# A change to a kernel

A Trainium2 kernel in raw Bass. Each change is traced through the code before it is run; then its result is given, and at the end why.

## The inputs

The reference program's inputs, by name, type and shape:

~~~text
L0_attn_a_x: float32 [16, 512, 128]
L0_attn_a_W_in: float32 [128, 512]
L0_attn_a_conv_w: float32 [4, 1, 256]
L0_attn_a_conv_b: float32 [256]
L0_attn_a_W_x: float32 [256, 96]
L0_attn_a_W_dt: float32 [64, 256]
L0_attn_a_b_dt: float32 [256]
L0_attn_a_A_log: float32 [256, 16]
L0_attn_a_D: float32 [256]
L0_attn_a_W_out: float32 [256, 128]
L0_attn_b_Wq: float32 [256, 128]
L0_attn_b_Wk: float32 [256, 128]
L0_attn_b_Wv: float32 [512, 128]
L0_attn_b_Wa: float32 [8, 128]
L0_attn_b_A_log: float32 [8]
L0_attn_b_dt_bias: float32 [8]
L0_attn_b_q_conv_w: float32 [256, 1, 4]
L0_attn_b_k_conv_w: float32 [256, 1, 4]
L0_attn_b_v_conv_w: float32 [512, 1, 4]
L0_attn_b_Wg: float32 [512, 128]
L0_attn_b_Wo: float32 [128, 512]
L0_attn_b_o_norm_w: float32 [64]
L0_ffn_gamma1: float32 [128]
L0_ffn_Wq: float32 [128, 128]
L0_ffn_bq: float32 [128]
L0_ffn_Wdown: float32 [128, 64]
L0_ffn_bdown: float32 [64]
L0_ffn_Wup: float32 [64, 256]
L0_ffn_bup: float32 [256]
L0_ffn_Wo: float32 [128, 128]
L0_ffn_bo: float32 [128]
L0_ffn_gamma2: float32 [128]
L0_ffn_Wg: float32 [128, 8]
L0_ffn_bg: float32 [8]
L0_ffn_We: float32 [8, 128, 128]
~~~

## The kernel

This version passes the check below. Parts that the changes do not touch are left out, as marked.

~~~python
import concourse.bass as bass
from concourse import mybir
from contextlib import ExitStack, contextmanager
F32 = mybir.dt.float32
BF16 = mybir.dt.bfloat16
ALU = mybir.AluOpType
ACT = mybir.ActivationFunctionType
AXX = mybir.AxisListType.X
P = 128
B = 16
T = 512
DM = 128
NT = T // P
# ... lines 14 to 21 left out
HD = DM // FH
LAT = 64
EX = 8
RMS_EPS = 1e-6
RH = 8
# ... lines 27 to 44 left out
    def count(self, per=1, k=None):
        return self.i * (2 * per) + self.c * per + (per if k is None else k)
# ... lines 47 to 50 left out
class Chain:
# ... lines 52 to 59 left out
    def end(self):
        assert self.n == self.per, self.n
def alloc(nc, ctx, tag=""):
    def sb(name, shape, dt=F32):
        return ctx.enter_context(nc.sbuf_tensor(tag + name, shape, dt))
# ... lines 65 to 77 left out
    for tb in range(NT):
        last = nc.vector.bn_stats(stats[:, tb, :], src[:, tb, :])
    link(last)
    nc.vector.memset(stats[:, NT, :], 0.0)
    for tb in range(NT):
        last = nc.vector.bn_aggr(mv[:, tb, :], stats[:, tb, :])
# ... lines 84 to 87 left out
    for tb in range(NT):
        last = nc.vector.tensor_scalar(dst[:, tb, :], src[:, tb, :], mv[:, tb, 0:1], rstd[:, tb:tb + 1],
                                       ALU.subtract, ALU.mult)
# ... lines 91 to 101 left out
    last = Batch(0, B - 1)
# ... lines 103 to 119 left out
def state_space(nc, x_in, x_out, w):
# ... lines 121 to 124 left out
    with layer_scope(nc) as ctx:
        sb, sem = alloc(nc, ctx)
# ... lines 127 to 137 left out
        w_out = sb("ss_w_out", [P, CT, DM])
        ident = sb("ss_ident", [P, P])
        pick = sb("ss_pick", [96, 2 * ST, P], BF16)
        xt, xc = sb("ss_xt", [P, 2, NT, DM]), sb("ss_xc", [P, 2, NT, DM])
        xn, z = sb("ss_xn", [P, NT, DM]), sb("ss_z", [P, NT, DM])
# ... lines 143 to 155 left out
        ps = ctx.enter_context(nc.psum_tensor("ss_ps", [P, 8, 512], F32))
# ... lines 157 to 168 left out
        y_ready, yT_ready, out_ps, xn_ready, stored = sem("ss_y_ready"), sem("ss_yT_ready"), sem("ss_out_ps"), sem("ss_xn_ready"), sem("ss_stored")
# ... lines 170 to 175 left out
        def _(sp):
            def load(n):
                sp.dma_start(xt[:, n.slot, :, :], rows(x_in, n.index())).then_inc(x_loaded[n.slot], 16)
            def store(n):
                sp.wait_ge(xn_ready, n.count())
                sp.dma_start(rows(x_out, n.index()), xn[:, :, :]).then_inc(stored, 16)
# ... lines 182 to 184 left out
            sp.sem_inc(stored, 16)
# ... lines 186 to 198 left out
            sp.wait_ge(stored, B * 16 + 16)
        @block.gpsimd
        def _(pool):
            link = Chain(pool, pool_step)
            link(pool.memset(ident[:, :], 0.0))
            diagonal(pool, link, ident[:, :], 0, [[-1, P]])
# ... lines 205 to 274 left out
        def _(dve):
# ... lines 276 to 290 left out
            def scans(mid, n):
                if n == 0:
                    inflow(mid, 0)
                for k in range(n * CT, (n + 1) * CT):
# ... lines 295 to 299 left out
                    nc.vector.tensor_tensor_scan(state[:, k % RS, :], dA[:, k % RA, :], dBu[:, k % RB, :], 0.0,
                                                 ALU.mult, ALU.add).then_inc(scan_done, 1)
            def finish(post, n):
                if n == 2:
                    dve.wait_ge(y_acc, post.count(NK))
                    for ct in range(CT):
                        last = nc.vector.scalar_tensor_tensor(out=y[:, ct, :], in0=h[:, post.slot, ct, :], scalar=d_skip[:, ct:ct + 1],
                                                              in1=ps[:, Y0 + ct, :], op0=ALU.mult, op1=ALU.add)
# ... lines 308 to 310 left out
                if n == 15:
                    dve.wait_ge(out_ps, post.count())
                    dve.wait_ge(xc_ready, post.count())
                    dve.wait_ge(stored, post.count(16))
                    nc.vector.tensor_tensor(xn[:, :, :], xc[:, post.slot, :, :],
                                            ps[:, EVEN, :].rearrange("p (n d) -> p n d", n=NT), ALU.add).then_inc(xn_ready, 1)
            def statistics(pre):
# ... lines 318 to 321 left out
                nc.vector.tensor_scalar(var[:, :], mv[:, :, 1], LN_EPS, None, ALU.add).then_inc(var_ready, 1)
            def prepare(pre, n):
# ... lines 324 to 327 left out
                if n == 6:
                    for ct in range(CT):
                        dve.wait_ge(h_sig, pre.count(CT, ct + 1))
                        nc.vector.scalar_tensor_tensor(out=h[:, pre.slot, ct, :], in0=ps[:, EVEN + ct, :], scalar=conv_b[:, ct:ct + 1],
                                                       in1=sig[:, ct, :], op0=ALU.add, op1=ALU.mult).then_inc(h_ready, 1)
# ... lines 333 to 350 left out
                if n == 15:
                    dve.wait_ge(ln_ready, pre.count())
                    nc.vector.scalar_tensor_tensor(out=dt[:, pre.slot, :, :], in0=u[:, :, :], scalar=0.0, in1=e[:, :, :],
                                                   op0=ALU.max, op1=ALU.add).then_inc(dt_ready, 1)
# ... lines 355 to 357 left out
                    link.end()
# ... lines 359 to 370 left out
        def _(pe):
# ... lines 372 to 374 left out
            def add_state(mid, n):
                for ct in range(CT):
                    k = n * CT + ct
                    pe.wait_ge(prod_ready, mid.count(NK, k + 1))
                    nc.tensor.matmul(ps[:, Y0 + ct, :], ident[:, :], prod[:, k % RP, :],
                                     start=(n == 0), stop=(n == ST - 1)).then_inc(y_acc, 1)
            def rows_and_sums(post, mid, n):
# ... lines 382 to 391 left out
                for summed in range(n - LAG, n - LAG + 1) if n < ST - 1 else range(ST - 1 - LAG, ST - LEFT):
                    if summed >= 0:
                        add_state(mid, summed)
# ... lines 395 to 402 left out
                        for ct in range(CT):
                            last = nc.tensor.matmul(ps[:, EVEN, tb * P:(tb + 1) * P], yT[:, ct, tb * P:(tb + 1) * P],
                                                    w_out[:, ct, :], start=(ct == 0), stop=(ct == CT - 1))
                    last.then_inc(out_ps, 1)
            def convolution(ct, taps):
                for tap in taps:
                    last = nc.tensor.matmul(ps[:, EVEN + ct, :], w_tap[:, tap, ct * P:(ct + 1) * P],
                                            zT[:, tap:tap + T], start=(tap == 0), stop=(tap == TAPS - 1))
                return last
            def prepare(mid, pre, n):
                if n == 1:
                    pe.wait_ge(z_ready, pre.count())
                    if mid:
                        pe.wait_ge(u_ready, mid.count(CT))
                    for tb in range(NT):
                        last = nc.tensor.transpose(ps[:, ODD, tb * P:(tb + 1) * P], z[:, tb, :], ident[:, :])
                    last.then_inc(zT_ps, 1)
                if n == 2:
                    pe.wait_ge(zT_ready, pre.count())
                    convolution(0, (0, 1))
                if n == 3:
                    convolution(0, (2, 3)).then_inc(h_ps, 1)
                if n == 4:
                    convolution(1, (0, 1))
                if n == 5:
                    convolution(1, (2, 3)).then_inc(h_ps, 1)
                if n == 7:
                    for ct in range(CT):
                        pe.wait_ge(h_ready, pre.count(CT, ct + 1))
                        nc.tensor.matmul(ps[:, EVEN + ct, :], w_in[:, CH + ct * P:CH + (ct + 1) * P],
                                         zT[:, PAD:PAD + T], start=True, stop=True).then_inc(gate_ps, 1)
                if n == 9:
                    pe.wait_ge(gate_ready, pre.count(CT))
                    for ct in range(CT):
                        last = nc.tensor.matmul(ps[0:RK, EVEN, :], w_x[:, ct, 0:RK], h[:, pre.slot, ct, :],
                                                start=(ct == 0), stop=(ct == CT - 1))
                    last.then_inc(ts_ps, 1)
                if n == 10:
                    for ct in range(CT):
                        last = nc.tensor.matmul(ps[0:96, ODD, :], w_bc[:, ct, :, :].rearrange("p r n -> p (r n)"),
                                                h[:, pre.slot, ct, :], start=(ct == 0), stop=(ct == CT - 1))
                    last.then_inc(bc_ps, 1)
                if n in (11, 12):
                    ct = n - 11
                    pe.wait_ge(ts_ready, pre.count())
                    if ct == 1:
                        pe.wait_ge(bc_ready, pre.count())
                    nc.tensor.matmul(ps[:, EVEN + ct, :], w_dt[:, ct * P:(ct + 1) * P], ts[:, :],
                                     start=True, stop=True).then_inc(dt_ps, 1)
            def body(post, mid, pre):
                for n in range(ST):
                    if mid:
                        rows_and_sums(post, mid, n)
                    if post:
                        finish(post, pre, n)
                    if pre:
                        prepare(mid, pre, n)
            pipelined(pe, body)
def feed_forward(nc, tag, x_in, x_out, w):
    SCALE = 1.0 / float(HD) ** 0.5
    S0, EX0, TURN, WIDE, KV0 = 0, 2, 4, 5, 6
    HE = EX // 2
    with layer_scope(nc) as ctx:
        sb, sem = alloc(nc, ctx, tag)
        ident = sb("ident", [P, P])
        wq, wdown = sb("wq", [P, DM]), sb("wdown", [P, LAT])
        wup = sb("wup", [LAT, 2 * DM])
        wo, wg, we = sb("wo", [P, DM]), sb("wg", [P, EX]), sb("we", [P, EX, DM])
        g1, g2, bdown = sb("g1", [P, 1]), sb("g2", [P, 1]), sb("bdown", [LAT, 1])
        b_q, b_up, bo, bg = sb("b_q", [P, DM]), sb("b_up", [P, 2 * DM]), sb("bo", [P, DM]), sb("bg", [P, EX])
        minus_half = sb("minus_half", [P, NT])
        xt, xc, z, zb = sb("xt", [P, 2, NT, DM]), sb("xc", [P, 2, NT, DM]), sb("z", [P, NT, DM]), sb("zb", [P, 2, NT, DM])
        stats, mv, stats2, mv2 = sb("stats", [P, NT + 1, 6]), sb("mv", [P, NT, 2]), sb("stats2", [P, NT + 1, 6]), sb("mv2", [P, NT, 2])
        var, rstd, ms, r1 = sb("var", [P, NT]), sb("rstd", [P, NT]), sb("ms", [P, NT]), sb("r1", [P, NT])
        ms2, r2 = sb("ms2", [P, NT]), sb("r2", [P, NT])
        hn, hT, down = sb("hn", [P, NT, DM]), sb("hT", [P, T]), sb("down", [LAT, T])
        q, kk, v = sb("q", [P, NT, DM]), sb("k", [P, NT, DM]), sb("v", [P, 2, NT, DM])
        qk = sb("qk", [P, 2, HD, FH * FH])
        pv = sb("pv", [P, 2, FH, DM])
        top, s, tot = sb("top", [P, NT, FH]), sb("s", [P, NT, FH, FH]), sb("tot", [P, NT, FH])
# ... lines 483 to 489 stand in the diff
        x_loaded = [sem("x_loaded0"), sem("x_loaded1")]
        xc_ready, var_ready, rstd_ready, z_ready = sem("xc_ready"), sem("var_ready"), sem("rstd_ready"), sem("z_ready")
        ms_ready, r1_ready, h_ready, zb_ready = sem("ms_ready"), sem("r1_ready"), sem("h_ready"), sem("zb_ready")
        hT_ps, hT_ready, qd_ps, down_ready, kv_ps, qkv_ready = sem("hT_ps"), sem("hT_ready"), sem("qd_ps"), sem("down_ready"), sem("kv_ps"), sem("qkv_ready")
        qk_ready, s_ps, s_ready, p_ready, pv_ready = sem("qk_ready"), sem("s_ps"), sem("s_ready"), sem("p_ready"), sem("pv_ready")
        o_done, attn_ready, attnT_ps, attnT_ready = sem("o_done"), sem("attn_ready"), sem("attnT_ps"), sem("attnT_ready")
        wo_ps, ms2_ready, r2_ready, xr_ready = sem("wo_ps"), sem("ms2_ready"), sem("r2_ready"), sem("xr_ready")
        h2_ready, h2T_ps, h2T_ready, lg_ps, lg_ready, eg_ready = sem("h2_ready"), sem("h2T_ps"), sem("h2T_ready"), sem("lg_ps"), sem("lg_ready"), sem("eg_ready")
        gates_ready, ex_ps, mixed, summed, xn_ready, stored = sem("gates_ready"), sem("ex_ps"), sem("mixed"), sem("summed"), sem("xn_ready"), sem("stored")
        block = ctx.enter_context(nc.Block())
        loads = [(wq[:, :], w["Wq"]), (wdown[:, :], w["Wdown"]), (wup[:, :], w["Wup"]), (wo[:, :], w["Wo"]),
                 (wg[:, :], w["Wg"]), (we[:, :, :], w["We"].rearrange("e d f -> d e f")),
                 (g1[:, :], w["gamma1"]), (g2[:, :], w["gamma2"]), (bdown[:, :], w["bdown"]),
                 (b_q[:, :], bc(w["bq"], P, DM)), (b_up[:, :], bc(w["bup"], P, 2 * DM)),
                 (bo[:, :], bc(w["bo"], P, DM)), (bg[:, :], bc(w["bg"], P, EX))]
        NW = len(loads)
        def heads(ap):
            return ap.rearrange("p (h d) -> p h d", d=HD)
        @block.sync
        def _(sp):
            def load(n):
                sp.dma_start(xt[:, n.slot, :, :], rows(x_in, n.index())).then_inc(x_loaded[n.slot], 16)
            def store(n):
                sp.wait_ge(xn_ready, n.count())
                sp.dma_start(rows(x_out, n.index()), xn[:, :, :]).then_inc(stored, 16)
            def slot_free(n):
                sp.wait_ge(z_ready, n.count())
                sp.wait_ge(xc_ready, n.count())
            sp.sem_inc(stored, 16)
            load(Batch(0, 0))
            load(Batch(0, 1))
            for dst, src in loads:
                sp.dma_start(dst, src).then_inc(weights_in, 16)
            batch_traffic(sp, load, store, slot_free)
            sp.wait_ge(stored, B * 16 + 16)
        @block.gpsimd
        def _(pool):
            link = Chain(pool, pool_step)
            link(pool.memset(ident[:, :], 0.0))
            diagonal(pool, link, ident[:, :], 0, [[-1, P]])
            pool.memset(minus_half[:, :], -0.5).then_inc(consts_ready, 1)
            pool.wait_ge(consts_ready, 1)
            pool.wait_ge(weights_in, NW * 16)
            def values(n, tb):
                if tb == 0:
                    pool.wait_ge(qkv_ready, n.count())
                pool.wait_ge(p_ready, n.count(NT, tb + 1))
                if tb >= 2:
                    pool.wait_ge(o_done, n.count(NT, tb - 1))
                pool.tensor_tensor(pv[:, tb % 2, :, :].rearrange("p g (h d) -> p g h d", d=HD),
                                   bc(s[:, tb, :, :].rearrange("p h g -> p g h").unsqueeze(3), P, FH, FH, HD),
                                   bc(heads(v[:, n.slot, tb, :]).unsqueeze(2), P, FH, FH, HD),
                                   ALU.mult).then_inc(pv_ready, 1)
            def body(post, mid, pre):
                if pre:
                    pool.wait_ge(var_ready, pre.count())
                    power(pool, rstd[:, :], var[:, :], minus_half[:, :]).then_inc(rstd_ready, 1)
                if post:
                    pool.wait_ge(ms2_ready, post.count())
                    power(pool, r2[:, :], ms2[:, :], minus_half[:, :]).then_inc(r2_ready, 1)
                if pre:
                    pool.wait_ge(ms_ready, pre.count())
                    power(pool, r1[:, :], ms[:, :], minus_half[:, :]).then_inc(r1_ready, 1)
                if mid:
                    values(mid, 0)
                if pre:
                    pool.wait_ge(z_ready, pre.count())
                    pool.wait_ge(r1_ready, pre.count())
                    pool.tensor_tensor(hn[:, :, :], z[:, :, :], bc(r1[:, :].unsqueeze(2), P, NT, DM),
                                       ALU.mult).then_inc(h_ready, 1)
                if mid:
                    values(mid, 1)
                if post:
                    pool.wait_ge(xc_ready, post.count())
                    pool.tensor_tensor(xr[:, :, :], x1[:, :, :], xc[:, post.slot, :, :], ALU.add).then_inc(xr_ready, 1)
                if pre:
                    pool.tensor_tensor(zb[:, pre.slot, :, :], z[:, :, :], bc(bo[:, :].unsqueeze(1), P, NT, DM),
                                       ALU.add).then_inc(zb_ready, 1)
                if mid:
                    values(mid, 2)
                    values(mid, 3)
            pipelined(pool, body)
        @block.scalar
        def _(act):
            act.wait_ge(weights_in, NW * 16)
            def exponentials(n, tb):
                act.wait_ge(s_ready, n.count(NT, tb + 1))
                act.activation(s[:, tb, :, :], s[:, tb, :, :], ACT.Exp, scale=SCALE).then_inc(p_ready, 1)
            def body(post, mid, pre):
                if post:
                    act.wait_ge(attnT_ps, post.count())
                    act.activation(attnT[:, :], ps[:, TURN, :], ACT.Copy).then_inc(attnT_ready, 1)
                if mid:
                    exponentials(mid, 0)
                    exponentials(mid, 1)
                if post:
                    act.wait_ge(h2T_ps, post.count())
                    act.activation(h2T[:, :], ps[:, TURN, :], ACT.Copy, scale=g2[:, :]).then_inc(h2T_ready, 1)
                    act.wait_ge(lg_ready, post.count())
                    act.activation(lg[:, :, :], lg[:, :, :], ACT.Exp).then_inc(eg_ready, 1)
                if mid:
                    exponentials(mid, 2)
                if pre:
                    act.wait_ge(hT_ps, pre.count())
                    act.activation(hT[:, :], ps[:, KV0, :], ACT.Copy, scale=g1[:, :]).then_inc(hT_ready, 1)
                    if post:
                        act.wait_ge(xr_ready, post.count())
                    act.wait_ge(x_loaded[pre.slot], pre.slot_count(16))
                    act.activation(xc[:, pre.slot, :, :], xt[:, pre.slot, :, :], ACT.Copy).then_inc(xc_ready, 1)
                    act.wait_ge(qd_ps, pre.count())
                    act.activation(down[:, :], ps[0:LAT, KV0 + 1, :], ACT.Identity, bias=bdown[:, :]).then_inc(down_ready, 1)
                if mid:
                    exponentials(mid, 3)
                if post:
                    act.wait_ge(gates_ready, post.count())
                    for tb in range(NT):
                        if tb >= 2:
                            act.wait_ge(summed, post.count(NT, tb - 1))
                        for half in range(2):
                            act.wait_ge(ex_ps, post.count(2 * NT, 2 * tb + half + 1))
                            for e in range(half * HE, (half + 1) * HE):
                                last = act.activation(mix[:, tb % 2, e, :],
                                                      ps[:, EX0 + half, (e % HE) * DM:(e % HE + 1) * DM],
                                                      ACT.Copy, scale=lg[:, tb, e:e + 1])
                            last.then_inc(mixed, 1)
            pipelined(act, body)
        @block.vector
        def _(dve):
            dve.wait_ge(weights_in, NW * 16)
            pre_link, mid_link, post_link = Chain(dve, pre_step, 4), Chain(dve, mid_step, 12), Chain(dve, post_step, 9)
            def statistics(n):
                pre_link.round(n)
                dve.wait_ge(x_loaded[n.slot], n.slot_count(16))
                norm_statistics(nc, pre_link, xt[:, n.slot, :, :], stats, mv)
                nc.vector.tensor_scalar(var[:, :], mv[:, :, 1], LN_EPS, None, ALU.add).then_inc(var_ready, 1)
            def normalised(n, mid):
                if mid:
                    dve.wait_ge(zb_ready, mid.count())
                dve.wait_ge(rstd_ready, n.count())
                link = pre_link
                normalise(nc, xt[:, n.slot, :, :], z, mv, rstd).then_inc(z_ready, 1)
                link(nc.vector.tensor_tensor(ms[:, :], rstd[:, :], rstd[:, :], ALU.mult))
                link(nc.vector.tensor_tensor(ms[:, :], ms[:, :], mv[:, :, 1], ALU.mult))
                nc.vector.tensor_scalar(ms[:, :], ms[:, :], RMS_EPS, None, ALU.add).then_inc(ms_ready, 1)
            def projected(n):
                dve.wait_ge(qd_ps, n.count())
                nc.vector.tensor_tensor(q[:, :, :], ps[:, TURN, :].rearrange("p (n d) -> p n d", n=NT),
                                        bc(b_q[:, :].unsqueeze(1), P, NT, DM), ALU.add)
                dve.wait_ge(kv_ps, n.count())
                for a, dst in enumerate((kk[:, :, :], v[:, n.slot, :, :])):
                    last = nc.vector.tensor_tensor(
                        dst.rearrange("p n (h d) -> p n h d", d=HD),
                        ps[:, KV0:KV0 + 2, :].rearrange("p a (m h e d) -> p (a m) h e d", h=FH, e=2, d=HD)[:, :, :, a, :],
                        bc(b_up[:, :].rearrange("p (h e d) -> p h e d", e=2, d=HD)[:, :, a, :].unsqueeze(1), P, NT, FH, HD),
                        ALU.add)
                last.then_inc(qkv_ready, 1)
                pre_link.end()
            def scores(n, tb):
                if tb == 0:
                    mid_link.round(n)
                    dve.wait_ge(qkv_ready, n.count())
                if tb >= 2:
                    dve.wait_ge(s_ps, n.count(NT, tb - 1))
                nc.vector.tensor_tensor(qk[:, tb % 2, :, :].rearrange("p d (h g) -> p d h g", g=FH),
                                        bc(heads(q[:, tb, :]).rearrange("p h d -> p d h").unsqueeze(3), P, HD, FH, FH),
                                        bc(heads(kk[:, tb, :]).rearrange("p g d -> p d g").unsqueeze(2), P, HD, FH, FH),
                                        ALU.mult).then_inc(qk_ready, 1)
            def less_maximum(n, tb):
                dve.wait_ge(s_ps, n.count(NT, tb + 1))
                sc = ps[:, S0 + tb % 2, 0:256].rearrange("p (h g) -> p h g", g=FH)
                mid_link(nc.vector.tensor_reduce(out=top[:, tb, :], in_=sc, op=ALU.max, axis=AXX))
                nc.vector.tensor_tensor(s[:, tb, :, :], sc, bc(top[:, tb, :].unsqueeze(2), P, FH, FH),
                                        ALU.subtract).then_inc(s_ready, 1)
            def weighted(n, tb):
                dve.wait_ge(p_ready, n.count(NT, tb + 1))
                mid_link(nc.vector.tensor_reduce(out=tot[:, tb, :], in_=s[:, tb, :, :], op=ALU.add, axis=AXX))
                mid_link(nc.vector.reciprocal(tot[:, tb, :], tot[:, tb, :]))
                dve.wait_ge(pv_ready, n.count(NT, tb + 1))
                nc.vector.tensor_reduce(out=attn[:, tb, :], in_=pv[:, tb % 2, :, :].rearrange("p g c -> p c g"),
                                        op=ALU.add, axis=AXX).then_inc(o_done, 1)
                dve.wait_ge(o_done, n.count(NT, tb + 1))
                nc.vector.tensor_tensor(heads(attn[:, tb, :]), heads(attn[:, tb, :]),
                                        bc(tot[:, tb, :].unsqueeze(2), P, FH, HD), ALU.mult).then_inc(attn_ready, 1)
                if tb == NT - 1:
                    mid_link.end()
            def attended(n):
                link = post_link
                link.round(n)
                dve.wait_ge(wo_ps, n.count())
                dve.wait_ge(zb_ready, n.count())
                link(nc.vector.tensor_tensor(x1[:, :, :], ps[:, WIDE, :].rearrange("p (n d) -> p n d", n=NT),
                                             zb[:, n.slot, :, :], ALU.add))
                norm_statistics(nc, link, x1, stats2, mv2)
                link(nc.vector.tensor_tensor(ms2[:, :], mv2[:, :, 0], mv2[:, :, 0], ALU.mult))
                link(nc.vector.tensor_tensor(ms2[:, :], ms2[:, :], mv2[:, :, 1], ALU.add))
                nc.vector.tensor_scalar(ms2[:, :], ms2[:, :], RMS_EPS, None, ALU.add).then_inc(ms2_ready, 1)
            def scaled(n):
                dve.wait_ge(r2_ready, n.count())
                nc.vector.tensor_tensor(h2[:, :, :], x1[:, :, :], bc(r2[:, :].unsqueeze(2), P, NT, DM),
                                        ALU.mult).then_inc(h2_ready, 1)
            def logits(n):
                dve.wait_ge(lg_ps, n.count())
                post_link(nc.vector.tensor_tensor(lg[:, :, :], ps[:, WIDE, 0:NT * EX].rearrange("p (n e) -> p n e", n=NT),
                                                  bc(bg[:, :].unsqueeze(1), P, NT, EX), ALU.add))
                post_link(nc.vector.tensor_reduce(out=lmax[:, :], in_=lg[:, :, :], op=ALU.max, axis=AXX))
                nc.vector.tensor_tensor(lg[:, :, :], lg[:, :, :], bc(lmax[:, :].unsqueeze(2), P, NT, EX),
                                        ALU.subtract).then_inc(lg_ready, 1)
            def gates(n):
                dve.wait_ge(eg_ready, n.count())
                post_link(nc.vector.tensor_reduce(out=gsum[:, :], in_=lg[:, :, :], op=ALU.add, axis=AXX))
# ... lines 700 to 715 stand in the diff
                    scores(mid, 1)
                if post:
                    attended(post)
                if pre:
                    statistics(pre)
                if mid:
                    less_maximum(mid, 0)
                    scores(mid, 2)
                if pre:
                    normalised(pre, mid)
                if mid:
                    less_maximum(mid, 1)
                if post:
                    scaled(post)
                if mid:
                    scores(mid, 3)
                    weighted(mid, 0)
                if post:
                    logits(post)
                if mid:
                    less_maximum(mid, 2)
                    weighted(mid, 1)
                if post:
                    gates(post)
                if mid:
                    less_maximum(mid, 3)
# ... lines 742 to 755 stand in the diff
            pe.wait_ge(weights_in, NW * 16)
            pe.wait_ge(consts_ready, 1)
            def scores(n, tb):
                pe.wait_ge(qk_ready, n.count(NT, tb + 1))
                if tb >= 2:
                    pe.wait_ge(s_ready, n.count(NT, tb - 1))
                for d in range(HD):
# ... lines 763 to 768 stand in the diff
                last.then_inc(done, 1)
            def body(post, mid, pre):
                if post:
                    pe.wait_ge(attn_ready, post.count(NT))
                    if mid:
                        pe.wait_ge(qkv_ready, mid.count())
                    turn(TURN, attn, attnT_ps)
                    pe.wait_ge(attnT_ready, post.count())
                    for tb in range(NT):
                        last = nc.tensor.matmul(ps[:, WIDE, tb * P:(tb + 1) * P], attnT[:, tb * P:(tb + 1) * P], wo[:, :],
                                                start=True, stop=True)
                    last.then_inc(wo_ps, 1)
                if mid:
                    scores(mid, 0)
                    scores(mid, 1)
                    scores(mid, 2)
                if post:
                    pe.wait_ge(h2_ready, post.count())
                    turn(TURN, h2, h2T_ps)
                    pe.wait_ge(h2T_ready, post.count())
                    for tb in range(NT):
                        last = nc.tensor.matmul(ps[:, WIDE, tb * EX:(tb + 1) * EX], h2T[:, tb * P:(tb + 1) * P], wg[:, :],
                                                start=True, stop=True)
                    last.then_inc(lg_ps, 1)
                if mid:
                    scores(mid, 3)
                if pre:
                    pe.wait_ge(h_ready, pre.count())
                    if mid:
                        pe.wait_ge(qkv_ready, mid.count())
                    turn(KV0, hn, hT_ps)
                    pe.wait_ge(hT_ready, pre.count())
                    nc.tensor.matmul(ps[0:LAT, KV0 + 1, :], wdown[:, :], hT[:, :], start=True, stop=True)
                    for tb in range(NT):
                        last = nc.tensor.matmul(ps[:, TURN, tb * P:(tb + 1) * P], hT[:, tb * P:(tb + 1) * P], wq[:, :],
                                                start=True, stop=True)
                    last.then_inc(qd_ps, 1)
                    pe.wait_ge(down_ready, pre.count())
                    for tb in range(NT):
                        last = nc.tensor.matmul(ps[:, KV0 + tb // 2, (tb % 2) * 256:(tb % 2) * 256 + 256],
# ... lines 809 to 821 stand in the diff
        sb, sem = alloc(nc, ctx)
        ident, minus_half = sb("nz_ident", [P, P]), sb("nz_minus_half", [P, NT])
        xt, z, zT = sb("nz_xt", [P, 2, NT, DM]), sb("nz_z", [P, NT, DM]), sb("nz_zT", [P, 2, PAD + T])
        stats, mv = sb("nz_stats", [P, NT + 1, 6]), sb("nz_mv", [P, NT, 2])
        var, rstd = sb("nz_var", [P, NT]), sb("nz_rstd", [P, NT])
        ps = ctx.enter_context(nc.psum_tensor("nz_ps", [P, 2, 512], F32))
        pool_step, consts_ready, dve_step = sem("nz_pool_step"), sem("nz_consts_ready"), sem("nz_dve_step")
        x_loaded = [sem("nz_x_loaded0"), sem("nz_x_loaded1")]
        stored = [sem("nz_stored0"), sem("nz_stored1")]
        var_ready, rstd_ready, z_ready = sem("nz_var_ready"), sem("nz_rstd_ready"), sem("nz_z_ready")
        zT_ps, zT_ready = sem("nz_zT_ps"), sem("nz_zT_ready")
        block = ctx.enter_context(nc.Block())
        @block.sync
        def _(sp):
            for a in range(2):
                sp.dma_start(xt[:, a, :, :], rows(x_in, a)).then_inc(x_loaded[a], 16)
            with sp.Fori(0, B // 2 - 1) as i:
                for a in range(2):
                    sp.wait_ge(z_ready, i * 2 + a + 1)
                    sp.dma_start(xt[:, a, :, :], rows(x_in, i * 2 + 2 + a)).then_inc(x_loaded[a], 16)
        @block.gpsimd
        def _(pool):
            link = Chain(pool, pool_step)
            link(pool.memset(ident[:, :], 0.0))
            diagonal(pool, link, ident[:, :], 0, [[-1, P]])
            link(pool.memset(zT[:, :, 0:PAD], 0.0))
            pool.memset(minus_half[:, :], -0.5).then_inc(consts_ready, 1)
            pool.wait_ge(consts_ready, 1)
            with pool.Fori(0, B) as i:
                pool.wait_ge(var_ready, i + 1)
                power(pool, rstd[:, :], var[:, :], minus_half[:, :]).then_inc(rstd_ready, 1)
        @block.vector
        def _(dve):
            link = Chain(dve, dve_step, 4)
            with dve.Fori(0, B // 2) as i:
                link.round(i)
                for a in range(2):
                    dve.wait_ge(x_loaded[a], i * 16 + 16)
                    norm_statistics(nc, link, xt[:, a, :, :], stats, mv)
                    nc.vector.tensor_scalar(var[:, :], mv[:, :, 1], LN_EPS, None, ALU.add).then_inc(var_ready, 1)
                    dve.wait_ge(rstd_ready, i * 2 + a + 1)
                    dve.wait_ge(zT_ps, i * 2 + a + 1)
                    normalise(nc, xt[:, a, :, :], z, mv, rstd).then_inc(z_ready, 1)
                link.end()
        @block.tensor
        def _(pe):
            pe.sem_inc(zT_ps, 1)
            pe.wait_ge(consts_ready, 1)
            with pe.Fori(0, B // 2) as i:
                for a in range(2):
                    pe.wait_ge(z_ready, i * 2 + a + 1)
                    pe.wait_ge(zT_ready, i * 2 + a + 1)
                    for tb in range(NT):
                        last = nc.tensor.transpose(ps[:, 0, tb * P:(tb + 1) * P], z[:, tb, :], ident[:, :])
                    last.then_inc(zT_ps, 1)
        @block.scalar
        def _(act):
            act.sem_inc(zT_ready, 1)
            for a in range(2):
                act.sem_inc(stored[a], 16)
            act.wait_ge(consts_ready, 1)
            with act.Fori(0, B // 2) as i:
                for a in range(2):
                    act.wait_ge(zT_ps, i * 2 + a + 2)
                    act.wait_ge(stored[a], i * 16 + 16)
                    act.activation(zT[:, a, PAD:PAD + T], ps[:, 0, :], ACT.Copy).then_inc(zT_ready, 1)
                    act.wait_ge(zT_ready, i * 2 + a + 2)
                    act.dma_start(zt_d[:, i * 2 + a, :], zT[:, a, :]).then_inc(stored[a], 16)
            for a in range(2):
                act.wait_ge(stored[a], B // 2 * 16 + 16)
def projections(nc, zt_d, k_d, q_d, d_d, v_d, w):
    NP = T // PCH
    assert NP == B
    KD, VD = RH * RN, RH * RV
    VT = P // B
    NV = PCH // VT
    REP = RN // J
    V0, D0, SS = 4, 6, 6
    with layer_scope(nc) as ctx:
        sb, sem = alloc(nc, ctx)
# ... lines 902 to 917 left out
        ps = ctx.enter_context(nc.psum_tensor("pr_ps", [P, 8, 512], F32))
# ... lines 919 to 1034 left out
        def _(dve):
# ... lines 1036 to 1044 left out
            def body(post, mid, pre):
                if mid:
# ... lines 1047 to 1052 left out
                    for h in range(HH):
                        last = nc.vector.tensor_scalar(du[:, h, :], ps[:, D0 + h, :], dt_b[:, h:h + 1], None, ALU.add)
# ... lines 1055 to 1062 left out
                    link(nc.vector.tensor_scalar(inv[:, :], root[:, :], 1e-6, None, ALU.add))
# ... lines 1064 to 1077 left out
                    link(nc.vector.scalar_tensor_tensor(out=du[:, :, :], in0=du[:, :, :], scalar=0.0, in1=de[:, :, :],
                                                        op0=ALU.max, op1=ALU.add))
# ... lines 1080 to 1082 left out
                    link.end()
# ... lines 1084 to 1128 left out
def recurrence(nc, k_d, q_d, d_d, v_d, sq_d):
# ... lines 1130 to 1136 left out
    with layer_scope(nc) as ctx:
        sb, sem = alloc(nc, ctx)
# ... lines 1139 to 1147 left out
        ident = sb("rc_ident", [P, P])
        neg_head, one_head = sb("rc_neg_head", [P, J]), sb("rc_one_head", [P, J])
        own4, neg_own = sb("rc_own4", [P, NC, CG]), sb("rc_neg_own", [P, CG])
        ps = ctx.enter_context(nc.psum_tensor("rc_ps", [P, 8, 512], F32))
# ... lines 1152 to 1164 left out
        def _(sp):
# ... lines 1166 to 1173 left out
            for par in range(2):
                sp.sem_inc(ring_out[par], 16)
# ... lines 1176 to 1192 left out
        def _(pool):
            link = Chain(pool, pool_step)
            link(pool.memset(ident[:, :], 0.0))
            diagonal(pool, link, ident[:, :], 0, [[-1, P]])
# ... lines 1197 to 1223 left out
        def _(dve):
            dve.wait_ge(consts_ready, 1)
            nc.vector.tensor_reduce(out=neg_own[:, :], in_=own4[:, :, :].rearrange("p c g -> p g c"), op=ALU.add,
                                    axis=AXX).then_inc(own_ready, 1)
# ... lines 1228 to 1231 left out
            def build(dst, slot, src, half, par, head, part):
                t0 = half * BLK + part * HB
# ... lines 1234 to 1244 left out
            with dve.Fori(0, T // SR) as i:
                for s in range(SR):
# ... lines 1247 to 1264 left out
                    for n, (c0, width, bank) in enumerate(PIECES):
                        dve.wait_ge(up_ps, i * SR * NPC + NPC * s + n + 1)
                        dve.wait_ge(faded_ready, i * SR * NPC + NPC * s + n + 1)
                        nc.vector.tensor_tensor(arg[:, c0:c0 + width], faded[:, c0:c0 + width], ps[:, bank, 0:width],
                                                ALU.add).then_inc(arg_ready, 1)
        @block.scalar
        def _(act):
# ... lines 1272 to 1281 left out
            act.sem_inc(q_copied, 1)
# ... lines 1283 to 1302 left out
        def _(pe):
# ... lines 1304 to 1308 left out
            def turn_keys(slot, first):
                for t in range(GRP):
                    last = nc.tensor.transpose(ps[:, TB, t * P:(t + 1) * P], kb[:, slot, first + t, :], ident[:, :])
# ... lines 1312 to 1320 left out
            pe.sem_inc(q_ps, 1)
# ... lines 1322 to 1359 left out
def outputs(nc, x_in, x_out, zt_d, sq_d, w):
# ... lines 1361 to 1363 left out
    with layer_scope(nc) as ctx:
        sb, sem = alloc(nc, ctx)
        ident, minus_half = sb("po_ident", [P, P]), sb("po_minus_half", [P, NT, RH])
        wg, wo, onorm = sb("po_wg", [P, VD]), sb("po_wo", [P, NVT, DM]), sb("po_onorm", [P, 1])
        xt, xn, zT = sb("po_xt", [P, NT, DM]), sb("po_xn", [P, NT, DM]), sb("po_zT", [P, 2, T])
# ... lines 1369 to 1372 left out
        ps = ctx.enter_context(nc.psum_tensor("po_ps", [P, 8, 512], F32))
# ... lines 1374 to 1378 left out
        oT_ps, oT_ready, wo_ps, xn_ready, stored = sem("po_oT_ps"), sem("po_oT_ready"), sem("po_wo_ps"), sem("po_xn_ready"), sem("po_stored")
# ... lines 1380 to 1383 left out
        def _(sp):
# ... lines 1385 to 1387 left out
            sp.sem_inc(stored, 16)
            def body(post, mid, pre):
# ... lines 1390 to 1398 left out
                if post:
                    sp.wait_ge(xn_ready, post.count())
                    sp.dma_start(rows(x_out, post.index()), xn[:, :, :]).then_inc(stored, 16)
# ... lines 1402 to 1404 left out
            sp.wait_ge(stored, B * 16 + 16)
        @block.gpsimd
        def _(pool):
            link = Chain(pool, pool_step)
            link(pool.memset(ident[:, :], 0.0))
            diagonal(pool, link, ident[:, :], 0, [[-1, P]])
# ... lines 1411 to 1442 left out
        def _(dve):
            dve.wait_ge(weights_in, 4 * 16)
            nc.vector.tensor_tensor(wo[:, :, :], wo[:, :, :], bc(onorm[:, :].unsqueeze(2), P, NVT, DM),
                                    ALU.mult).then_inc(wo_ready, 1)
            link = Chain(dve, dve_step, 1)
            def body(post, mid, pre):
                if mid:
# ... lines 1450 to 1455 left out
                    link(nc.vector.tensor_reduce(out=ssum[:, :, :], in_=o2[:, :, :].rearrange("p n (h v) -> p n h v", v=RV),
                                                 op=ALU.add, axis=AXX))
                    nc.vector.tensor_scalar(ssum[:, :, :], ssum[:, :, :], 1.0 / RV, 1e-5, ALU.mult, ALU.add).then_inc(ss_ready, 1)
                    dve.wait_ge(eg_ready, mid.count())
                    nc.vector.tensor_tensor(o[:, :, :], o[:, :, :], eg[:, :, :], ALU.mult).then_inc(oe_ready, 1)
                    link.end()
                if post:
                    dve.wait_ge(wo_ps, post.count())
                    dve.wait_ge(xt_loaded, post.count(16))
                    dve.wait_ge(stored, post.count(16))
                    nc.vector.tensor_tensor(xn[:, :, :], ps[:, WO + post.slot, :].rearrange("p (n d) -> p n d", n=NT), xt[:, :, :],
                                            ALU.add).then_inc(xn_ready, 1)
            pipelined(dve, body)
        @block.tensor
        def _(pe):
            pe.wait_ge(wo_ready, 1)
            pe.wait_ge(consts_ready, 1)
            def body(post, mid, pre):
# ... lines 1474 to 1480 left out
                if post:
                    pe.wait_ge(y_ready, post.count())
                    for tb in range(NT):
                        if tb >= 2:
                            pe.wait_ge(oT_ready, post.count(NT, tb - 1))
                        for c in range(NVT):
                            last = nc.tensor.transpose(ps[:, OT + tb % 2, c * P:(c + 1) * P],
                                                       y[:, post.slot, tb, c * P:(c + 1) * P], ident[:, :])
# ... lines 1489 to 1495 left out
def hybrid(nc, ins, out):
# ... lines 1497 to 1500 left out
    x1, x2, x3 = (scratch(f"x{n}", [B, T, DM]) for n in (1, 2, 3))
# ... lines 1502 to 1547 left out
~~~

## The check

Each version is built for the chip and then run in the instruction-level simulator with its race detector on. The run must end, and the outputs must be finite and agree with the reference within bounds. A version can fail by a data race, a semaphore race, a deadlock, NaN or inf, wrong values, a read of memory that it has not written, or a refusal by the build. The simulator fills memory that was never written with NaN and refuses most reads of bytes that still belong to an earlier tile. The race detector takes semaphore waits and drains, with what follows from them, as order. Queue order serves between TensorE's matmuls and transposes, except in the row-tile case below; on another engine it does not order a compute instruction's write after an earlier compute instruction's read, whatever the distance. It also counts as data races, when nothing orders them, two engines on one PSUM bank and 32-partition quadrant, reads included; two matmuls from different row tiles of one tiling mode into one bank and quadrant; and two Pool instructions in which different Q7 cores both read or both write the same 16 partitions, the cores being counted from each operand's start partition. A wait on an engine's compute instruction covers its earlier compute instructions. Most reads of SBUF or PSUM bytes last written under another tensor's name are refused, padding included.

## Change 1, to the kernel above

~~~diff
--- before.py
+++ after.py
@@ -483,7 +483,7 @@
         attn, attnT = sb("attn", [P, NT, DM]), sb("attnT", [P, T])
         x1, xr, h2, h2T = sb("x1", [P, NT, DM]), sb("xr", [P, NT, DM]), sb("h2", [P, NT, DM]), sb("h2T", [P, T])
         lg, lmax, gsum = sb("lg", [P, NT, EX]), sb("lmax", [P, NT]), sb("gsum", [P, NT])
-        mix, comb, xn = sb("mix", [P, 2, EX, DM]), sb("comb", [P, NT, DM]), sb("xn", [P, NT, DM])
+        mix, xn = sb("mix", [P, 2, EX, DM]), sb("xn", [P, NT, DM])
         ps = ctx.enter_context(nc.psum_tensor(tag + "ps", [P, 8, 512], F32))
         weights_in, pool_step, consts_ready = sem("weights_in"), sem("pool_step"), sem("consts_ready")
         pre_step, mid_step, post_step = sem("pre_step"), sem("mid_step"), sem("post_step")
@@ -700,16 +700,13 @@
                 post_link(nc.vector.reciprocal(gsum[:, :], gsum[:, :]))
                 nc.vector.tensor_tensor(lg[:, :, :], lg[:, :, :], bc(gsum[:, :].unsqueeze(2), P, NT, EX),
                                         ALU.mult).then_inc(gates_ready, 1)
-            def experts(n, tb):
-                dve.wait_ge(mixed, n.count(2 * NT, 2 * tb + 2))
-                nc.vector.tensor_reduce(out=comb[:, tb, :], in_=mix[:, tb % 2, :, :].rearrange("p e f -> p f e"),
-                                        op=ALU.add, axis=AXX).then_inc(summed, 1)
-                if tb == NT - 1:
-                    dve.wait_ge(summed, n.count(NT))
-                    dve.wait_ge(xr_ready, n.count())
-                    dve.wait_ge(stored, n.count(16))
-                    nc.vector.tensor_tensor(xn[:, :, :], xr[:, :, :], comb[:, :, :], ALU.add).then_inc(xn_ready, 1)
-                    post_link.end()
+            def finished(n):
+                dve.wait_ge(summed, n.count(NT))
+                dve.wait_ge(xr_ready, n.count())
+                dve.wait_ge(stored, n.count(16))
+                nc.vector.tensor_tensor(xn[:, :, :], xr[:, :, :], ps[:, WIDE, :].rearrange("p (n d) -> p n d", n=NT),
+                                        ALU.add).then_inc(xn_ready, 1)
+                post_link.end()
             def body(post, mid, pre):
                 if mid:
                     scores(mid, 0)
@@ -742,14 +739,10 @@
                     weighted(mid, 2)
                 if pre:
                     projected(pre)
-                if post:
-                    experts(post, 0)
                 if mid:
                     weighted(mid, 3)
                 if post:
-                    experts(post, 1)
-                    experts(post, 2)
-                    experts(post, 3)
+                    finished(post)
             pipelined(dve, body)
         @block.tensor
         def _(pe):
@@ -763,6 +756,19 @@
                     last = nc.tensor.matmul(ps[:, S0 + tb % 2, 0:256], ident[:, :],
                                             qk[:, tb % 2, d, :], start=(d == 0), stop=(d == HD - 1))
                 last.then_inc(s_ps, 1)
+            def experts(n, tb):
+                for half in range(2):
+                    if tb >= 1:
+                        pe.wait_ge(mixed, n.count(2 * NT, 2 * tb - 1 + half))
+                    nc.tensor.matmul(ps[:, EX0 + half, :], h2T[:, tb * P:(tb + 1) * P],
+                                     we[:, half * HE:(half + 1) * HE, :].rearrange("p e f -> p (e f)"),
+                                     start=True, stop=True).then_inc(ex_ps, 1)
+            def expert_sum(n, tb):
+                pe.wait_ge(mixed, n.count(2 * NT, 2 * tb + 2))
+                for e in range(EX):
+                    last = nc.tensor.matmul(ps[:, WIDE, tb * P:(tb + 1) * P], ident[:, :], mix[:, tb % 2, e, :],
+                                            start=(e == 0), stop=(e == EX - 1))
+                last.then_inc(summed, 1)
             def turn(bank, src, done):
                 for tb in range(NT):
                     last = nc.tensor.transpose(ps[:, bank, tb * P:(tb + 1) * P], src[:, tb, :], ident[:, :])
@@ -809,13 +815,11 @@
                                                 down[:, tb * P:(tb + 1) * P], wup[:, :], start=True, stop=True)
                     last.then_inc(kv_ps, 1)
                 if post:
-                    for tb in range(NT):
-                        for half in range(2):
-                            if tb >= 1:
-                                pe.wait_ge(mixed, post.count(2 * NT, 2 * tb - 1 + half))
-                            nc.tensor.matmul(ps[:, EX0 + half, :], h2T[:, tb * P:(tb + 1) * P],
-                                             we[:, half * HE:(half + 1) * HE, :].rearrange("p e f -> p (e f)"),
-                                             start=True, stop=True).then_inc(ex_ps, 1)
+                    experts(post, 0)
+                    for tb in range(1, NT):
+                        experts(post, tb)
+                        expert_sum(post, tb - 1)
+                    expert_sum(post, NT - 1)
             pipelined(pe, body)
 def normalised_columns(nc, x_in, zt_d):
     with layer_scope(nc) as ctx:
~~~

### Trace

1. Hunks in order.
 - Allocation: `comb` ([P, NT, DM]) is dropped; `mix` and `xn` remain.
 - DVE `experts`, a reduction of `mix` into `comb`, becomes `finished`. It waits on `summed`, `xr_ready` and `stored`, then reads PSUM bank `WIDE` = 5.
 - DVE body: the four `experts` calls go and `finished(post)` comes last, after `weighted(mid, 3)`.
 - PE gains `experts` (banks 2 and 3) and `expert_sum` (`ident` times `mix` into bank 5, incrementing `summed`).
 - PE body: experts and sums are interleaved.

2. Operands. `expert_sum` takes `ident` [128,128] as stationary operand and `mix[:, tb % 2, e, :]` [128,128] as moving operand, both F32 in SBUF. Its output is 128 columns at tb*128 of one bank. The four tb groups fill 512 fp32, exactly 2 KiB. `finished` has one PSUM input and one SBUF input, which the Trainium skill's PSUM page allows for VectorE. Memory use only falls. `ident` comes from Pool and is covered by `pe.wait_ge(consts_ready, 1)`.

3. Accumulation flags. Within a tb, e=0 has start and e=7 has stop. The start for tb=1 clears the bits of the whole bank but not its data, according to the Trainium skill's PSUM page. Group tb=0 has issued all 8 matmuls by then, so no open group loses its bits. The value is the sum over 8 experts of the gated output, as the reduction gave.

4. Could the new cycle between `mixed` and `summed` deadlock? Counts within one batch:
 - `experts(0)` has no wait and raises `ex_ps` by 2. ACT tb=0 brings `mixed` to 1, 2.
 - `experts(1)` waits for `mixed` 1, 2. `expert_sum(0)` waits for 2 and makes `summed` 1.
 - `experts(2)` waits for 3, 4, from ACT tb=1, which has no `summed` wait. `expert_sum(1)` makes `summed` 2.
 - ACT tb=2 waits `summed` >= 1, already met, and gives `mixed` 5, 6. `experts(3)` waits for these; `expert_sum(2)` waits for 6.
 - ACT tb=3 waits `summed` >= 2, met, and gives 7, 8. `expert_sum(3)` waits for 8 and makes `summed` 4.
 Every wait has its increment ahead of it, so this cycle closes without a hang.

5. Is `mix` reused safely? ACT tb=2 overwrites slot 0 after `summed` 1, which `expert_sum(0)` attaches to its last matmul; tb=3 likewise for slot 1. In the next round ACT reaches tb=0 only past `h2T_ps`, which PE issues after the previous `expert_sum(3)`. Both slots are covered. For banks 2 and 3, next-round `experts(0)` follows `expert_sum(3)`, whose `mixed` wait of 8 covers all ACT reads.

6. DVE ordering and chain counts. `post_link` has 9 steps: 1 in `attended`, a norm-statistics pair, 2 for `ms2`, 2 in `logits`, 2 in `gates`. This agrees with `pre_link`, where the same pair plus 2 gives 4. The removed reductions used no link, so `end()` still sees 9. `finished` comes after `weighted(mid, 3)`, and nothing in that call depends on `xn`. `stored` is primed with 16, so batch 0 waits for 16 and proceeds.

7. Bank 5 within a round. PE writes the `wo` product. DVE reads it in `attended`, and PE waits `h2_ready`, a later DVE increment, before writing logits there. DVE `logits` reads them; then come `lg_ready`, `eg_ready`, `gates_ready`, ACT `mixed`, and PE waits `mixed` 2 before `expert_sum(0)` writes bank 5. That order is complete. DVE `finished` reads the bank after `summed` reaches NT, so the producer side is ordered too.

8. Bank 5 across rounds. What holds the next `wo` matmul back until `finished` has read? Take round R with post=0, mid=1, pre=2, and round R+1 with post=1, mid=2. The DVE order at the end of R is `projected(2)` (`qkv_ready` for batch 2), `weighted(1, 3)` (`attn_ready` for batch 1 reaches its count of 4), then `finished(0)`, which increments `xn_ready`. PE in R+1 executes:
 - `pe.wait_ge(attn_ready, post.count(NT))`: batch 1's count, raised before `finished(0)`.
 - `pe.wait_ge(qkv_ready, mid.count())`: batch 2, raised earlier still.
 - `turn(TURN, attn, attnT_ps)`, then `pe.wait_ge(attnT_ready, post.count())`.
 - matmuls into `ps[:, WIDE, ...]`.

9. Does `attnT_ready` bring `finished(0)` in indirectly? ACT waits only `attnT_ps`, from PE, before that copy. Its earlier work in R waited on `attnT_ps`, `s_ready`, `h2T_ps`, `lg_ready`, `hT_ps`, `xr_ready`, `x_loaded`, `qd_ps`, `gates_ready`, `summed` and `ex_ps`. Of these the DVE-made ones (`lg_ready`, `gates_ready`, `s_ready`) precede `finished(0)` in DVE order. Pool's `xr_ready` for batch 0 is an input to `finished`, not a consequence. The readers of `xn_ready` are SP stores, and PE waits on no SP semaphore here beyond the weights. So no path leads from the DVE read to the PE write.

10. Consequence. After `expert_sum(3)` of batch 0, PE may run through four transposes and a small ACT handshake and write bank 5 while DVE still reads 512 columns. All four quadrants match. Before the change the last DVE read of bank 5 was `logits`, ahead of `weighted(mid, 3)`, so `attn_ready` covered it; the new read falls outside that cover. The interior of `pipelined` is left out; printed lines show no barrier.

11. Other places: `xr` for the next batch is written by Pool after `ms2_ready`, which DVE raises after `finished`. `xn` is protected by `stored`. `x1` is rewritten by DVE only after Pool's `xr_ready`, awaited in `finished`.

12. Weighing. Deadlock, flags, operands and slot reuse all close. The unordered pair is `finished`'s read of bank 5 against the next round's `wo` matmuls, repeated every round from post=0 to post=1. It lacks order on every schedule, and a detector working from waits should report it before any wrong value is compared. The forecast is a data race.

Verdict before the run: it fails with a data race (chance of passing: 5 in 100).

### Result

The version failed with a data race.

~~~text
PsumBankConflict: PSUM bank conflict (core 0): PE WRITE(f1_ps) and the earlier DVE READ(f1_ps) both use PSUM bank 5, partitions 0-31, and nothing orders them: the earlier instruction is DVE instruction #1662 and engine PE is only synchronized with DVE instructions through #1661.
Prior Instruction I-4835 : DVE TensorTensor wait:S[f1_stored]>=R[DVE_tmp_4832] out=[dt.float32@f1_xn_set:[[512, 128], [1, 512]]] in=[dt.float32@f1_xr_set:[[512, 128], [1, 512]], dt.float32@f1_ps_set+2560:[[4096, 128], [1, 512]]] op=AluOpType.add  update:S[f1_xn_ready]++1
Current Instruction I-5402 :  PE Matmult wait:S[f1_attnT_ready]>=R[PE_tmp_5240] out=[dt.float32@f1_ps_set+2560:[[4096, 128], [1, 128]]] in=[dt.float32@f1_wo_set:[[128, 128], [1, 128]], dt.float32@f1_attnT_set:[[512, 128], [1, 128]]] start_tensor_calc=True stop_tensor_calc=True tile_size=(128, 128) tile_position=(0, 0) 
~~~

## Trying a fix

Steps 8 to 10 found it. DVE #1662 (I-4835) is the `finished` read of bank 5, PE I-5402 the next round's `wo` matmul; #1661 is the last instruction of `weighted(mid, 3)`, where `attn_ready` stops. With `finished` moved before it, the existing `attn_ready` wait covers the read.

~~~diff
--- before.py
+++ after.py
@@ -740,8 +740,8 @@
                 if pre:
                     projected(pre)
+                if post:
+                    finished(post)
                 if mid:
                     weighted(mid, 3)
-                if post:
-                    finished(post)
             pipelined(dve, body)
         @block.tensor
~~~

PE's `attn_ready` wait then counts an increment issued after `finished`, so bank 5 is free for the `wo` matmuls. The risk is a deadlock: `finished` needs `summed`, `xr_ready` and `stored`, but the printed PE, ACT and Pool lines before those wait on nothing from `weighted(mid, 3)`. Counts and chain totals stay the same. The left-out SP traffic and a fault hidden by the first remain small risks. Chance of passing: 91 in 100.

The patched version passed the check.

The pass confirms that `finished` before `weighted(mid, 3)` closes the race without a deadlock in the simulator; the patched version was not run on a chip. It is a cure, with no new wait or count. `weighted(mid, 3)` now comes after the wait for `summed`. "#1661 is the last instruction of `weighted(mid, 3)`" is only likely, since the message does not name that instruction. No other printed place needs the mend.

## Why change 1 failed

The rule comes from the check and from the Trainium skill's PSUM page: two engines on one bank and quadrant need order. A wait on an engine's compute instruction covers that engine's earlier compute instructions, not its later ones. Before the change, DVE's last read of bank 5 was in `logits`, ahead of the multiply that raises `attn_ready`.

A chip could be harmed (not run): the page measures TensorE write against VectorE read as `PSUM_COLLISION` with mostly wrong reads, and the matmul could also replace the sums before DVE reads them.

The trace in hindsight. Steps 8 to 10 decided it and hold. The counts recompute: `mixed` waits 1 to 6 and 8, ACT's `summed` waits 1 and 2, nine `post_link` steps as 1+2+2+2+2. Step 6 inferred the two links of `norm_statistics` from the count of 4, and steps 9 and 10 rested on the left-out interior of `pipelined`; the race report confirms that nothing there orders the pair. The patched version settles the open doubts on deadlock, `mix` slots and accumulation groups for the simulator.

To carry over. When a pipelined kernel gains a late PSUM read in a bank that the next round rewrites, check that the writer waits, directly or through other engines, for an increment that is ordered at or after that read. An increment on an earlier instruction of the reading engine does not cover it.
